# A change to a kernel

A Trainium2 kernel in Tile. Each change is traced through the code before it is run; then its result is given, and at the end why.

## The inputs

The reference program's inputs, by name, type and shape:

~~~text
L0_attn_x: float32 [8, 1024, 256]
L0_attn_W_kv_down: float32 [256, 128]
L0_attn_W_k_up: float32 [128, 256]
L0_attn_W_v_up: float32 [128, 256]
L0_attn_W_q: float32 [256, 256]
L0_attn_W_q_rope: float32 [256, 32]
L0_attn_W_k_rope: float32 [128, 32]
L0_attn_W_o: float32 [256, 256]
L0_ffn_wqkv: float32 [2, 256, 1536]
L0_ffn_q_scale: float32 [2, 64]
L0_ffn_k_scale: float32 [2, 64]
L0_ffn_wo: float32 [2, 512, 256]
L0_ffn_ln_g: float32 [2, 256]
L0_ffn_ln_b: float32 [2, 256]
L0_ffn_w1: float32 [2, 256, 1364]
L0_ffn_b1: float32 [2, 1364]
L0_ffn_w2: float32 [2, 682, 256]
L0_ffn_b2: float32 [2, 256]
~~~

## The kernel

This version passes the check below. Parts that the changes do not touch are left out, as marked.

~~~python
import itertools
import math
from contextlib import ExitStack
import numpy as np
import concourse.bass as bass
import concourse.tile as tile
from concourse import mybir
from concourse._compat import with_exitstack
from concourse.masks import make_identity
F32 = mybir.dt.float32
AF = mybir.ActivationFunctionType
ALU = mybir.AluOpType
AX = mybir.AxisListType
PSUM = bass.MemoryType.PSUM
P = 128
D = 256
T = 1024
NT = T // P
EPS = 1e-5
MASKED = 1e30
TOP = 3e38
NH, HD, DR = 16, 16, 32
NPAIR = NH // 2
KD = HD + DR
# ... lines 25 to 29 left out
DEPTH, HEADS, DH, WINDOW = 2, 8, 64, 128
# ... lines 31 to 34 left out
CH = 512
# ... lines 36 to 38 left out
        self.nc, self.pattern, self.n = nc, pattern, 0
# ... lines 40 to 74 left out
):
    nc = tc.nc
    B = x.shape[0]
    const = ctx.enter_context(tc.tile_pool(name="const", bufs=1))
    dram = ctx.enter_context(tc.tile_pool(name="dram", bufs=1, space=bass.MemoryType.DRAM))
    ident = const.tile([P, P], F32, name="ident")
    make_identity(nc, ident)
    half = const.tile([P, 16], F32, name="half")
# ... lines 83 to 106 left out
                ps = psum.tile([P, 512], F32, tag="mm", name=f"psn{b}_{g}_{c}")
# ... lines 108 to 110 left out
    def mla(ctx: ExitStack, verdict):
        wp = ctx.enter_context(tc.tile_pool(name="w_mla", bufs=1))
        p1 = ctx.enter_context(tc.tile_pool(name="p1", bufs=1))
# ... lines 114 to 116 left out
        late = ctx.enter_context(tc.tile_pool(name="late", bufs=1))
        small = ctx.enter_context(tc.tile_pool(name="small1", bufs=2))
        pscore = ctx.enter_context(tc.tile_pool(name="pscore", bufs=2, space=PSUM))
        pacc = ctx.enter_context(tc.tile_pool(name="pacc", bufs=1, space=PSUM))
        psum = ctx.enter_context(tc.tile_pool(name="psum1", bufs=2, space=PSUM))
        of = (even, odd)
# ... lines 123 to 156 left out
        for dst, src, plain in ((wqr, wqrope, (1, 1, 0, 0)), (wkr, wkrope.unsqueeze(1), (1, 0, 1, 0))):
# ... lines 158 to 177 left out
        vs = []
# ... lines 179 to 183 left out
        ers = [late.tile([P, 1280 + 2048 * c], F32, name=f"er{c}") for c in range(2)]
        most = wp.tile([P, B * 12], F32, name="most")
        least = wp.tile([P, B * 12], F32, name="least")
        class Batch:
# ... lines 188 to 192 left out
            def statistics(self, n, part):
# ... lines 194 to 210 left out
                self.found.append((mv, rstd))
            def normalise(self, n, part):
                mv, rstd = self.found[n]
                if part == 0:
                    if n == 0:
                        self.xn = []
                    self.xn.append(p1.tile([P, 4, D], F32, tag="xn", name=f"xn{self.b}_{n}", bufs=3))
                xn = self.xn[n]
                for i in (2 * part, 2 * part + 1):
                    nc.vector.tensor_scalar(
                        xn[:, i, :], self.x[:, 4 * n + i, :], mv[:, i, 0:1], rstd[:, i : i + 1],
                        ALU.subtract, ALU.mult,
                    )
            def turn(self, n):
                if n == 0:
                    self.xnT = p1.tile([P, 2, T], F32, tag="xnT", name=f"xnT{self.b}")
                for c in range(2):
                    ps = psum.tile([P, 512], F32, tag="mm", name=f"psn{self.b}_{n}_{c}")
# ... lines 229 to 231 left out
            def dense(self, name, ws, rhs, n, c):
                if c == 0:
                    self.sums[name, n] = psum.tile([P, 512], F32, tag="mm", name=f"{name}{self.b}_{n}")
                ps = self.sums[name, n]
                times(ps, ws[c], rhs[c][:, HALF[n]], c == 0, c == len(ws) - 1)
                return self.sums.pop((name, n)) if c == len(ws) - 1 else None
            def down(self, n, c):
                if n == c == 0:
                    self.xnc = [self.xnT[:, 0, :], self.xnT[:, 1, :]]
                    self.ckvT = p1.tile([P, T], F32, tag="ckvT", name=f"ckvT{self.b}")
# ... lines 242 to 244 left out
            def rope_q(self, n, c):
                if n == c == 0:
                    self.rq = p1.tile([P, T], F32, tag="rq", name=f"rq{self.b}")
                ps = self.dense("psrq", [wqr[:, 0, :], wqr[:, 1, :]], self.xnc, n, c)
                if ps is not None:
                    nc.vector.tensor_tensor(self.rq[:, HALF[n]], ps, tab[:, 0, HALF[n]], ALU.mult)
            def rope_k(self, n):
                if n == 0:
                    self.rk = p1.tile([P, T], F32, tag="rk", name=f"rk{self.b}")
                ps = self.dense("psrk", [wkr[:, 0, :]], [self.ckvT], n, 0)
                nc.vector.tensor_tensor(self.rk[:, HALF[n]], ps, tab[:, 1, HALF[n]], ALU.mult)
            def query(self, m, n, c):
                if m == 0 and n == 1 and c == 0:
                    self.q = of[self.b % 2].tile([P, 2, T], F32, tag="q", name=f"q{self.b}")
                ps = self.dense(f"psq{m}_", [wq[:, 0, m, :], wq[:, 1, m, :]], self.xnc, n, c)
                if ps is not None:
                    on_a(self.q[:, m, HALF[n]], ps)
            def keys(self, m, n):
                if n == 0:
                    if m == 0:
                        self.k = []
                    for e in range(2):
                        g = 2 * m + e
                        self.k.append(of[self.b % 2].tile([P, T], F32, tag=f"k{g}", name=f"k{self.b}_{g}"))
                ps = self.dense(f"psk{m}_", [wk[:, m, :]], [self.ckvT], n, 0)
                for e in range(2):
                    nc.scalar.activation(
                        self.k[2 * m + e][:, HALF[n]], ps, AF.Identity, scale=mask[:, e : e + 1]
                    )
            def value(self, g):
                self.v = vs[self.b % 2]
                ps = psum.tile([P, 512], F32, tag="mm", name=f"psv{self.b}_{g}")
# ... lines 277 to 283 left out
            def block(self, c, kb):
                q0 = max(c * 512, kb * P)
                w = (c + 1) * 512 - q0
# ... lines 287 to 291 left out
                return q0, w, ers[c][:, at : at + w]
            def rotary(self, c, kb):
                q0, w, er = self.block(c, kb)
                ps = psum.tile([P, 512], F32, tag="mm", name=f"psR{self.b}_{c}_{kb}")
                times(ps[:, :w], self.rk[:, kb * P : (kb + 1) * P], self.rq[:, q0 : q0 + w], True, True)
                n = 12 * self.b + 8 * (1 - c) + kb
                nc.scalar.activation(er, ps[:, :w], AF.Exp, scale=SCALE, accum_out=most[:, n : n + 1])
                nc.vector.tensor_reduce(least[:, n : n + 1], er, AX.X, ALU.min)
                if q0 == kb * P:
                    nc.gpsimd.affine_select(
                        out=er[:, :P], in_=er[:, :P], pattern=[[1, P]],
                        compare_op=ALU.is_ge, fill=0.0, base=0, channel_multiplier=-1,
                    )
            def start(self):
                b = self.b
                self.onat = late.tile([P, NT, NH, HD], F32, tag="onat", name=f"onat{b}")
                self.rs = small.tile([P, NT, NH], F32, tag="rs", name=f"rs{b}")
                self.acc = {}
            def scores(self, key, parts):
                two = [pscore.tile([P, 2, 512], F32, tag="sc", name=f"sc{self.b}_{key}_{i}") for i in range(2)]
                lo = 0
                for c, g, kb in parts:
                    q0, w, _ = self.block(c, kb)
                    for n in range(4):
                        rows = slice(32 * n, 32 * n + 32)
                        nc.tensor.matmul(
                            two[n // 2][:, n % 2, lo : lo + w], self.k[g][rows, kb * P : (kb + 1) * P],
                            self.q[rows, g // 2, q0 : q0 + w], start=True, stop=True,
                        )
                    lo += w
                pts = []
                for i, sc in enumerate(two):
                    pt = late.tile([P, 2, 512], F32, tag="pt", name=f"pt{self.b}_{key}_{i}", bufs=6)
                    nc.scalar.activation(pt, sc, AF.Exp, scale=SCALE)
                    pts.append(pt)
                return pts
            def turned(self, parts, pts):
# ... lines 329 to 333 left out
                er = er.unsqueeze(1)
                for pt in pts:
                    t = pt.rearrange("p j (s w) -> p (j s) w", w=w)
                    nc.vector.tensor_tensor(t, t, er.to_broadcast([P, 1024 // w, w]), ALU.mult)
            def values(self, parts, pts):
                lo, ended = 0, []
                for c, g, kb in parts:
                    q0, w, _ = self.block(c, kb)
                    if kb == 0:
                        self.acc[g] = pacc.tile([P, 512], F32, tag=f"acc{g % 2}", name=f"acc{self.b}_{c}_{g}")
                    for n in range(4):
                        h = 4 * g + n
                        nc.tensor.matmul(
                            self.acc[g][32 * n : 32 * n + 32, q0 - c * 512 :],
                            self.v[:, kb, h * VW : h * VW + 32], pts[n // 2][:, n % 2, lo : lo + w],
                            start=(kb == 0), stop=(kb == 4 * c + 3),
                        )
                    lo += w
                    if kb == 4 * c + 3:
                        oT = late.tile([P, 512], F32, tag="oaT", name=f"oaT{self.b}_{c}_{g}", bufs=2)
                        on_a(oT, self.acc.pop(g))
                        ended.append((c, g, oT))
                return ended
            def finished(self, c, g, oT):
                ps = psum.tile([P, 4, 4, 32], F32, tag="mm", name=f"pst{self.b}_{c}_{g}")
                for i in range(4):
                    flip(ps[:, i].rearrange("p h d -> p (h d)"), oT[:, i * P : (i + 1) * P])
                r = self.rs[:, 4 * c : 4 * c + 4, 4 * g : 4 * g + 4]
                nc.vector.reciprocal(r, ps[:, :, :, HD])
                nc.vector.tensor_tensor(
                    self.onat[:, 4 * c : 4 * c + 4, 4 * g : 4 * g + 4, :], ps[:, :, :, :HD],
                    r.unsqueeze(3).to_broadcast([P, 4, 4, HD]), ALU.mult,
                )
            def out_turn(self, t):
                if t == 4:
                    self.oTs, self.adds = {}, {}
                elif t == 0:
                    verdict(self.rs.rearrange("p t h -> p (t h)"), f"a{self.b}")
                ps = psum.tile([P, 4, P], F32, tag="mm", name=f"pso{self.b}_{t}")
                for i in range(4):
                    flat = self.onat[:, t + i // 2].rearrange("p h d -> p (h d)")
                    flip(ps[:, i, :], flat[:, (i % 2) * P : (i % 2 + 1) * P])
                self.oTs[t] = late.tile([P, 4, P], F32, tag="oT", name=f"oT{self.b}_{t}", bufs=2)
                on_a(self.oTs[t], ps)
            def out_add(self, t, i):
                if i == 0:
                    self.adds[t] = psum.tile([P, 2, D], F32, tag="mm", name=f"psx{self.b}_{t}")
                ps = self.adds[t]
                for c in range(2):
                    times(ps[:, i], self.oTs[t][:, 2 * i + c, :], wout[:, c, :], c == 0, c == 1)
                if i == 1:
                    del self.oTs[t], self.adds[t]
                    two = slice(t, t + 2)
# ... lines 387 to 389 left out
        def at(step, who, name, *args):
            beside.setdefault(step, []).append((who, name, args))
        for step, who, *what in (
            (0, 1, "load"), (0, 0, "query", 1, 1, 0), (0, 0, "query", 1, 1, 1),
            (1, 0, "value", 2),
            (2, 0, "keys", 1, 0),
            (3, 0, "keys", 1, 1), (3, 1, "statistics", 0, 0),
# ... lines 397 to 404 left out
            (12, 0, "rotary", 0, 2), (12, 1, "turn", 0), (12, 1, "normalise", 1, 0),
# ... lines 406 to 408 left out
            (16, 1, "turn", 1),
# ... lines 410 to 416 left out
            (24, 1, "keys", 0, 0), (24, 1, "value", 0),
            (25, 1, "value", 1),
            (26, 1, "keys", 0, 1),
# ... lines 420 to 428 left out
        ):
            at(step, who, *what)
        batches = [Batch(b) for b in range(B)]
        def do(b, step, only=(-1, 0, 1)):
            for who, name, args in beside.get(step, []):
                if who in only and 0 <= b + who < B:
                    getattr(batches[b + who], name)(*args)
        units = []
        for c in (1, 0):
            for g in (0, 2):
                k0 = 4 * c
                units += [[(c, i, kb)] for kb in range(k0 + 1) for i in (g, g + 1)]
                units.append([(c, g, k0 + 2), (c, g + 1, k0 + 2)])
                units += [[(c, i, k0 + 1), (c, i, k0 + 3)] for i in (g, g + 1)]
        for step in range(len(units)):
            do(-1, step)
        E = mybir.EngineType
        line, done = [], []
        with tc.manual_schedule(engines={E.PE, E.DVE, E.Activation, E.Pool}):
            for b in range(B + 1):
                for step in range(len(units) if b < B else 9):
                    if b < B:
                        if step == 0:
                            batches[b].start()
                        line.append((batches[b], units[step], batches[b].scores(step, units[step])))
                    if len(line) > 1 or b == B:
                        for bt, unit, pts in line[-2 : -1] if b < B else line[-1:] if step == 0 else []:
                            bt.turned(unit, pts)
                    ended = []
                    if len(line) > 2 or b == B and line:
                        bt, unit, pts = line.pop(0)
                        ended = [(bt, e) for e in bt.values(unit, pts)]
                    if done:
                        bt, e = done.pop(0)
                        bt.finished(*e)
                    done += ended
                    do(b, step)
        ok = small.tile([P, 2, B * 12], F32, tag="okr", name="okr", bufs=1)
        nc.vector.tensor_scalar(ok[:, 0, :], most, TURN, None, ALU.is_le)
        nc.vector.tensor_scalar(ok[:, 1, :], least, 1 / TURN, None, ALU.is_ge)
        verdict.add(ok.rearrange("p m n -> p (m n)"), "turn")
    ST = CH // P
    NF = HID // P
    FULL = NF * P
    REST = HID - FULL
    def local(ctx: ExitStack, verdict):
        wa = ctx.enter_context(tc.tile_pool(name="w_att", bufs=1))
        small = ctx.enter_context(tc.tile_pool(name="small3", bufs=4))
        px = ctx.enter_context(tc.tile_pool(name="l_x", bufs=3))
        pxT = ctx.enter_context(tc.tile_pool(name="l_xT", bufs=2))
# ... lines 479 to 485 stand in the diff
        ones = p1.tile([P, 32], F32, name="ones_l")
        nc.gpsimd.memset(ones, 1.0)
        rest_hid = p1.tile([P, CH], F32, name="rest_hid")
        nc.gpsimd.memset(rest_hid, 0.0)
        nc.gpsimd.memset(rest_hid[32:64], 1.0)
        stats = p1.tile([P, 2, B * DEPTH * NT], F32, name="stats")
        xs = [dram.tile([P, NT, D], F32, tag=f"xs{b}", name=f"xs{b}") for b in range(B)]
        ys = [dram.tile([T + 1, D], F32, tag=f"y{i}", name=f"y{i}") for i in range(3)]
        zero = p1.tile([1, P], F32, name="zero")
        nc.gpsimd.memset(zero, 0.0)
        for y in ys:
            nc.sync.dma_start(y[0:1, P:], zero)
        H = DH // 2
        def load_attention(l):
            w = {}
            w["qkv"] = wa.tile([P, 2, 3 * INNER], F32, tag="qkv", name=f"l_qkv{l}")
            nc.sync.dma_start(w["qkv"], wqkv[l].rearrange("(c p) e -> p c e", p=P))
            for name, src in (("cos", xpos_cos), ("sin", xpos_sin)):
                w[name] = wa.tile([P, NT, 2, DH], F32, tag=name, name=f"l_{name}{l}")
                nc.scalar.dma_start(w[name], src)
                f = wa.tile([P, 2, DH], F32, tag=f"f{name}", name=f"l_f{name}{l}")
                for i, sc_ in enumerate((q_scale, k_scale)):
# ... lines 508 to 512 left out
                nc.vector.tensor_tensor(
                    w[name], w[name], f.unsqueeze(1).to_broadcast([P, NT, 2, DH]), ALU.mult
                )
            return w
        def load_o(l):
            w = wa.tile([P, 4, D], F32, tag="o", name=f"l_o{l}")
            for g in range(2):
                for j in range(4):
                    h = 4 * g + j
                    nc.sync.dma_start(
                        w[32 * j : 32 * j + 32, 2 * g : 2 * g + 2],
                        wo[l, h * DH : (h + 1) * DH].rearrange("(a p) e -> p a e", a=2),
# ... lines 525 to 563 left out
        def load_x2(b, n):
            xt = p1.tile([P, ST, D], F32, tag="x2", name=f"x2_{b}_{n}")
# ... lines 566 to 578 left out
        def normalise(t, found):
            mv, rstd = found
            for i in range(ST):
                nc.vector.tensor_scalar(
                    t[:, i, :], t[:, i, :], mv[:, i, 0:1], rstd[:, i : i + 1], ALU.subtract, ALU.mult
                )
        def turn(dst, off, t, key, w=None):
            for c in range(2):
                ps = psum.tile([P, CH], F32, tag="mm", name=f"pst{key}_{c}")
                for i in range(ST):
                    nc.tensor.transpose(ps[:, i * P : (i + 1) * P], t[:, i, c * P : (c + 1) * P], ident)
                if w is None:
                    evac(dst[:, c, off : off + CH], ps)
                else:
                    nc.scalar.activation(
                        dst[:, c, off : off + CH], ps, AF.Identity, scale=w["gain"][:, c : c + 1],
                        bias=w["shift"][:, c : c + 1],
                    )
        def stream(b, l):
            xs_ = px.tile([P, NT, D], F32, tag="xs", name=f"xs{b}_{l}")
            parts = [slice(ST * n, ST * n + ST) for n in range(NCH)]
# ... lines 600 to 611 left out
            for n in range(NCH):
                turn(xT, 1 + n * CH, xs_[:, parts[n]], f"s{b}_{l}_{n}")
                yield xs_, xT
        qT = p1.tile([P, 4, T], F32, name="qT")
# ... lines 616 to 618 left out
        turns = itertools.cycle(pairs)
        class Pass:
            def __init__(self, n, l, b, w, x_, xT):
                self.n, self.l, self.b, self.w, self.x_, self.xT = n, l, b, w, x_, xT
                self.y = ys[n % 3]
                self.hs, self.rot, self.vs, self.kTs, self.pts, self.oTs = {}, {}, {}, {}, {}, {}
            def key(self, i):
                return f"{self.b}_{self.l}_{i}"
            def left(self, i):
                return (self.xT[:, 0, 1 + i * P : 1 + (i + 1) * P], self.xT[:, 1, i * P : (i + 1) * P])
            def qk(self, i):
                key, w = self.key(i), self.w
                A, S = w["cos"], w["sin"]
                qk = next(turns).rearrange("p (n j) (m d) -> p n (j m) d", n=2, d=DH)
                for n in range(2):
                    for c in range(2):
                        nc.tensor.matmul(
                            qk[:, n].rearrange("p h d -> p (h d)"), self.left(i)[c],
                            w["qkv"][:, c, n * INNER : (n + 1) * INNER], start=(c == 0), stop=(c == 1),
                        )
                sq = p1.tile([P, 2, HEADS, DH], F32, tag="sq", name=f"sq{key}")
                nc.scalar.activation(sq, qk, AF.Square)
                t1 = p1.tile([P, 2, HEADS, DH], F32, tag="t1", name=f"t1{key}", bufs=3)
                nc.vector.tensor_tensor(t1, qk, A[:, i].unsqueeze(2).to_broadcast([P, 2, HEADS, DH]), ALU.mult)
                t2 = p1.tile([P, 2, HEADS, DH], F32, tag="t2", name=f"t2{key}")
                for lo, hi in ((0, H), (H, 0)):
                    nc.vector.tensor_tensor(
                        t2[:, :, :, lo : lo + H], qk[:, :, :, hi : hi + H],
                        S[:, i, :, lo : lo + H].unsqueeze(2).to_broadcast([P, 2, HEADS, H]), ALU.mult,
                    )
                ss = small.tile([P, 2, HEADS], F32, tag="ss", name=f"ss{key}")
                nc.vector.tensor_reduce(ss, sq, AX.X, ALU.add)
                nc.vector.tensor_scalar(ss, ss, 1e-24, None, ALU.max)
                rn = small.tile([P, 2, HEADS], F32, tag="rn", name=f"rn{key}")
                rsqrt(rn.rearrange("p i h -> p (i h)"), ss.rearrange("p i h -> p (i h)"), 2 * HEADS)
                nc.gpsimd.tensor_tensor(t1, t1, t2, ALU.add)
                nc.gpsimd.tensor_tensor(t1, t1, rn.unsqueeze(3).to_broadcast([P, 2, HEADS, DH]), ALU.mult)
                self.rot[i] = t1
            def v(self, i):
                key = self.key(i)
                pv = psum.tile([P, INNER], F32, tag="mm", name=f"pv{key}")
                for c in range(2):
                    nc.tensor.matmul(
                        pv, self.left(i)[c], self.w["qkv"][:, c, 2 * INNER :], start=(c == 0), stop=(c == 1)
# ... lines 663 to 727 stand in the diff
                    oTs[i // 2] = p2.tile([P, 4, 2 * P], F32, tag="oT", name=f"oT{key}")
                at = self.n * NT + i
# ... lines 730 to 740 stand in the diff
                two = slice(2 * n, 2 * n + 2)
                ps = psum.tile([P, 2, D], F32, tag="mm", name=f"psw{key}_{n}")
                for i in range(2):
                    for c in range(4):
                        nc.tensor.matmul(
                            ps[:, i, :], oT[:, c, i * P : (i + 1) * P], self.w["o"][:, c, :],
                            start=(c == 0), stop=(c == 3),
                        )
                nc.vector.tensor_tensor(x_[:, two], ps, x_[:, two], ALU.add)
                rows = slice(2 * n * P, (2 * n + 2) * P)
                nc.sync.dma_start(y[rows, :P].rearrange("(t p) d -> p t d", p=P), x_[:, two, :P])
                rows = slice(2 * n * P + 1, (2 * n + 2) * P + 1)
                nc.sync.dma_start(y[rows, P:].rearrange("(t p) d -> p t d", p=P), x_[:, two, P:])
                m, o = divmod(2 * n + 2, ST)
                if o == 0:
                    self.hs[m - 1] = p2.tile([P, ST, D], F32, tag="h", name=f"h{key}_{m - 1}")
                    rows = slice((m - 1) * CH, m * CH)
                    nc.sync.dma_start(self.hs[m - 1], y[rows].rearrange("(t p) d -> p t d", p=P))
        passes = [(l, b) for l in range(DEPTH) for b in range(B)]
        made = {}
        chunks = [(n, m) for n in range(len(passes)) for m in range(NCH)]
        ds, found = {}, {}
        def look_at_chunk(k):
            if k < len(chunks):
                n, m = chunks[k]
                found[k] = statistics(made[n].hs[m], f"h{made[n].key(m)}")
        def norm_chunk(k):
            if k < len(chunks):
                n, m = chunks[k]
                normalise(made[n].hs[m], found.pop(k))
        def turn_chunk(k, w):
            if k < len(chunks):
                n, m = chunks[k]
                ds[k] = p2.tile([P, 2, CH], F32, tag="d", name=f"d{made[n].key(m)}")
                turn(ds[k], 0, made[n].hs.pop(m), f"h{made[n].key(m)}", w)
        def mlp():
# ... lines 777 to 783 left out
            for k, (q, n) in enumerate(chunks):
                l, b, x_ = made[q].l, made[q].b, made[q].x_
                key = made[q].key(n)
                d = ds.pop(k)
                def up(i):
                    ps = psum.tile([P, CH], F32, tag="mm", name=f"ag{key}_{i}")
# ... lines 790 to 792 left out
                hid = p1.tile([P, NF, CH], F32, tag="hid", name=f"hid{key}")
                for i in range(NF):
# ... lines 795 to 798 left out
                    nc.vector.scalar_tensor_tensor(
                        hid[:, i, :], a, w["b1"][:, 2 * i : 2 * i + 1], ge, ALU.add, ALU.mult
# ... lines 801 to 804 left out
                last = slice(2 * NF, 2 * NF + 1)
                nc.scalar.activation(
                    ge[:REST], both[64 : 64 + REST], AF.Gelu, bias=w["b1"][64 : 64 + REST, last]
                )
                nc.vector.scalar_tensor_tensor(
                    rest_hid[:REST], both[:REST], w["b1"][:REST, last], ge[:REST], ALU.add, ALU.mult
# ... lines 811 to 815 left out
                for g in range(ST // 2):
                    two = slice(ST * n + 2 * g, ST * n + 2 * g + 2)
                    ps = psum.tile([P, 2, D], F32, tag="mm", name=f"psy{key}_{g}")
                    for t in range(2):
                        cols = slice((2 * g + t) * P, (2 * g + t + 1) * P)
                        for i in range(NF + 1):
                            left = hid[:, i, cols] if i < NF else rest_hid[:, cols]
                            nc.tensor.matmul(ps[:, t, :], left, w["2"][:, i, :], start=(i == 0), stop=(i == NF))
                    nc.vector.tensor_tensor(x_[:, two], ps, x_[:, two], ALU.add)
                    part = slice(ST * n + 2 * g, ST * n + 2 * g + 2)
                    if l + 1 < DEPTH:
                        nc.sync.dma_start(xs[b][:, part], x_[:, part])
                    else:
                        rows = slice(n * CH + 2 * g * P, n * CH + (2 * g + 2) * P)
                        both = xt[:, 2 * g : 2 * g + 2]
                        nc.vector.tensor_tensor(both, x_[:, part], both, ALU.add)
                        nc.sync.dma_start(out[b, rows].rearrange("(t p) d -> p t d", p=P), both)
                    if g == 0:
                        norm_chunk(k + 1)
                        yield
                    else:
                        if k + 1 < len(chunks) and made[chunks[k + 1][0]].l > l:
                            w = load_mlp(l + 1)
                        turn_chunk(k + 1, w)
                yield
        LAG = 11
        windows = len(passes) * NT
        streams = {}
        def ahead(n):
            if n < len(passes):
                l, b = passes[n]
                if n not in streams:
                    streams[n] = stream(b, l)
                return next(streams[n])
        w = load_attention(0)
        for _ in range(3 + NCH):
            first = ahead(0)
        ready = {0: first}
# ... lines 854 to 864 stand in the diff
                n, i = divmod(step, NT)
                if step < windows and i == 0:
                    l, b = passes[n]
                    if n and b == 0:
                        o = w["o"]
                        w = load_attention(l)
                        w["o"] = o
                    made[n] = Pass(n, l, b, w, *ready.pop(n))
# ... lines 873 to 885 stand in the diff
                elif 0 <= j < windows - 1 and (j + 1) % (B * NT) == 0:
                    w["o"] = load_o(passes[(j + 1) // NT][0])
                if step >= LAG - 2:
                    next(units, None)
                if late:
                    each(step, "qk", 0)
                    each(step, "v", 0)
                if i >= NT - 5 and step < windows:
                    got = ahead(n + 1)
                    if got:
                        ready[n + 1] = got
            for _ in units:
                pass
        ok = p1.tile([P, 2, B * DEPTH * NT], F32, name="okl")
        for m, top in enumerate((HIGH, 1 / LOW)):
            nc.vector.tensor_scalar(ok[:, m, :], stats[:, m, :], top, None, ALU.is_le)
        verdict.add(ok.rearrange("p m n -> p (m n)"), "local")
    def general_mla(ctx: ExitStack):
        wp = ctx.enter_context(tc.tile_pool(name="w_mla", bufs=1))
        xp = ctx.enter_context(tc.tile_pool(name="x_mla", bufs=2))
        p1 = ctx.enter_context(tc.tile_pool(name="p1", bufs=1))
        p2 = ctx.enter_context(tc.tile_pool(name="p2", bufs=2))
        small = ctx.enter_context(tc.tile_pool(name="small1", bufs=4))
        psum = ctx.enter_context(tc.tile_pool(name="psum1", bufs=3, space=PSUM))
        evac = Evacuate(nc, "va")
        def load_x(b):
            xt = xp.tile([P, NT, D], F32, tag="x", name=f"x{b}")
            for g in range(2):
# ... lines 914 to 930 left out
        with nc.allow_non_contiguous_dma(reason="weights, once"):
            for c in range(2):
                rows = slice(c * P, (c + 1) * P)
                for j in range(2):
                    o = j * 64 + HD
                    nc.sync.dma_start(wqa[:, c, o : o + DR], W_q_rope[rows, :])
                    nc.sync.dma_start(wqb[:, c, o : o + HR], W_q_rope[rows, HR:])
                    nc.sync.dma_start(wqb[:, c, o + HR : o + DR], W_q_rope[rows, :HR])
# ... lines 939 to 962 left out
        nc.gpsimd.affine_select(
            out=mask[:, T - P :], in_=mask[:, T - P :], pattern=[[-1, P]], compare_op=ALU.is_ge,
            fill=MASKED, base=0, channel_multiplier=1,
        )
        def rope(dst, wa, wb, rhs, scale, name):
            k = len(rhs)
            for n in range(2):
                cols = slice(n * 512, (n + 1) * 512)
                parts = []
                for w, tab, s in ((wa, cosT, "a"), (wb, sinT, "b")):
                    ps = psum.tile([P, 512], F32, tag="mm", name=f"ps{name}{s}{n}")
# ... lines 974 to 976 left out
                    nc.vector.scalar_tensor_tensor(r, ps, scale, tab[:, cols], ALU.mult, ALU.mult)
                    parts.append(r)
                nc.gpsimd.tensor_tensor(dst[:, cols], parts[0], parts[1], ALU.add)
        for b in range(B):
            xnT = p2.tile([P, 2, T], F32, tag="xnT", name=f"xnT{b}")
            norm_transposed(xt, xnT, 0, p2, "xn", small, psum, evac, f"a{b}")
            ckvT = p2.tile([P, T], F32, tag="ckvT", name=f"ckvT{b}")
            for n in range(2):
                cols = slice(n * 512, (n + 1) * 512)
                ps = psum.tile([P, 512], F32, tag="mm", name=f"psc{b}_{n}")
                for c in range(2):
                    nc.tensor.matmul(ps, wkvd[:, c, :], xnT[:, c, cols], start=(c == 0), stop=(c == 1))
                evac(ckvT[:, cols], ps)
# ... lines 990 to 995 left out
            for g in range(NT // 2):
                ps = psum.tile([P, 512], F32, tag="mm", name=f"psv{b}_{g}")
# ... lines 998 to 1002 left out
                evac(v[:, 2 * g : 2 * g + 2, :].rearrange("p a d -> p (a d)"), ps)
            nxt = load_x(b + 1) if b + 1 < B else None
            onat = p1.tile([P, NT, D], F32, tag="onat", name=f"onat{b}")
            for pr in range(NPAIR):
                qp = p2.tile([P, T], F32, tag="qp", name=f"qp{b}_{pr}")
                kp = p2.tile([P, T], F32, tag="kp", name=f"kp{b}_{pr}")
                for n in range(2):
                    cols = slice(n * 512, (n + 1) * 512)
                    ps = psum.tile([P, 512], F32, tag="mm", name=f"psk{b}_{pr}_{n}")
                    nc.tensor.matmul(ps, wk[:, pr, :], ckvT[:, cols], start=True, stop=True)
                    nc.vector.tensor_tensor(kp[:, cols], ps, rk[:, cols], ALU.add)
                    ps = psum.tile([P, 512], F32, tag="mm", name=f"psq{b}_{pr}_{n}")
# ... lines 1015 to 1018 left out
                    nc.vector.scalar_tensor_tensor(qp[:, cols], ps, QS, rq[:, cols], ALU.mult, ALU.add)
                acc = psum.tile([P, NT, 2, HD], F32, tag="acc", name=f"acc{b}_{pr}", bufs=1)
                sums = small.tile([P, NT, 2], F32, tag="sums", name=f"sums{b}_{pr}")
                for qt in range(NT):
                    nk = (qt + 1) * P
                    scs = []
                    for j in range(2):
                        rows = slice(64 * j, 64 * j + KD)
                        sc = psum.tile([P, T], F32, tag="big", name=f"sc{b}_{pr}_{qt}_{j}", bufs=2)
                        for k0 in range(0, nk, 512):
                            k1 = min(nk, k0 + 512)
                            nc.tensor.matmul(
                                sc[:, k0:k1], qp[rows, qt * P : nk], kp[rows, k0:k1], start=True, stop=True
                            )
                        scs.append(sc)
                    for j, sc in enumerate(scs):
                        h = 2 * pr + j
                        key = f"{b}_{h}_{qt}"
                        pt = p2.tile([P, T], F32, tag="p", name=f"p{key}", bufs=3)
                        low = small.tile([P, 1], F32, tag="low", name=f"low{key}")
                        nc.vector.tensor_tensor_reduce(
                            out=pt[:, :nk], in0=sc[:, :nk], in1=mask[:, T - nk :], scale=1.0, scalar=TOP,
                            op0=ALU.add, op1=ALU.min, accum_out=low,
                        )
                        nc.scalar.activation(
                            pt[:, :nk], pt[:, :nk], AF.Exp, bias=low, scale=-1.0,
                            accum_out=sums[:, qt, j : j + 1],
                        )
                        for g0 in range(0, qt + 1, 4):
                            g1 = min(qt + 1, g0 + 4)
                            ps = psum.tile([P, 512], F32, tag="mm", name=f"pst{key}_{g0}")
                            for kb in range(g0, g1):
                                nc.tensor.transpose(
                                    ps[:, (kb - g0) * P : (kb - g0 + 1) * P],
                                    pt[:, kb * P : (kb + 1) * P], ident,
                                )
                            pT = p2.tile([P, 512], F32, tag="pT", name=f"pT{key}_{g0}", bufs=4)
                            evac(pT[:, : (g1 - g0) * P], ps[:, : (g1 - g0) * P])
                            for kb in range(g0, g1):
                                nc.tensor.matmul(
                                    acc[:, qt, j, :], pT[:, (kb - g0) * P : (kb - g0 + 1) * P],
                                    v[:, kb, h * HD : (h + 1) * HD], start=(kb == 0), stop=(kb == qt),
                                )
                rs = small.tile([P, NT, 2], F32, tag="rs", name=f"rs{b}_{pr}")
                nc.vector.reciprocal(rs, sums)
                nc.vector.tensor_tensor(
                    onat[:, :, pr * 2 * HD : (pr + 1) * 2 * HD].rearrange("p t (j d) -> p t j d", j=2),
                    acc, rs.unsqueeze(3).to_broadcast([P, NT, 2, HD]), ALU.mult,
                )
            for t in range(NT):
                ps = psum.tile([P, 512], F32, tag="mm", name=f"pso{b}_{t}")
                for c in range(2):
                    nc.tensor.transpose(ps[:, c * P : (c + 1) * P], onat[:, t, c * P : (c + 1) * P], ident)
                oT = p2.tile([P, 2, P], F32, tag="oT", name=f"oT{b}_{t}")
                evac(oT.rearrange("p c t -> p (c t)"), ps[:, :D])
                ps = psum.tile([P, 512], F32, tag="mm", name=f"psx{b}_{t}")
# ... lines 1075 to 1080 left out
    def load_layer(l, wf):
# ... lines 1082 to 1109 left out
        W.append(w)
    def load_tables(wf, tmp):
        raw = {}
        for name, src in (("cos", xpos_cos), ("sin", xpos_sin)):
            raw[name] = tmp.tile([P, NT, 2, DH], F32, name=f"x{name}")
            nc.sync.dma_start(raw[name], src)
        H = DH // 2
        for l in range(DEPTH):
            s = tmp.tile([P, 2, DH], F32, name=f"sc{l}")
            r = tmp.tile([P, 2, DH], F32, name=f"scr{l}")
# ... lines 1120 to 1123 left out
            for name, f in (("cos", s), ("sin", r)):
                W[l][name] = wf.tile([P, NT, 2, DH], F32, name=f"{name}{l}")
                nc.vector.tensor_tensor(
                    W[l][name], raw[name], f.unsqueeze(1).to_broadcast([P, NT, 2, DH]), ALU.mult
                )
    def general_local(ctx: ExitStack):
        p1 = ctx.enter_context(tc.tile_pool(name="f1", bufs=1))
        p2 = ctx.enter_context(tc.tile_pool(name="f2", bufs=2))
        p3 = ctx.enter_context(tc.tile_pool(name="f3", bufs=3))
        small = ctx.enter_context(tc.tile_pool(name="small2", bufs=4))
        psum = ctx.enter_context(tc.tile_pool(name="psum2", bufs=3, space=PSUM))
        evac = Evacuate(nc, "va")
        mask = p1.tile([P, 2, WINDOW], F32, name="mask2")
        nc.gpsimd.memset(mask, 0.0)
        nc.gpsimd.affine_select(
            out=mask[:, 0, :], in_=mask[:, 0, :], pattern=[[1, WINDOW]], compare_op=ALU.is_ge,
            fill=MASKED, base=0, channel_multiplier=-1,
        )
        nc.gpsimd.affine_select(
            out=mask[:, 1, :], in_=mask[:, 1, :], pattern=[[-1, WINDOW]], compare_op=ALU.is_ge,
            fill=MASKED, base=0, channel_multiplier=1,
        )
        ones = p1.tile([P, P], F32, name="ones")
        nc.gpsimd.memset(ones, 1.0)
        mean = p1.tile([P, P], F32, name="mean")
# ... lines 1149 to 1157 left out
        def window(l, b, w, xT, before):
# ... lines 1159 to 1161 left out
            qk = psum.tile([P, 2, HEADS, DH], F32, tag="big", name=f"qk{key}", bufs=2)
# ... lines 1163 to 1168 left out
            pv = psum.tile([P, INNER], F32, tag="mm", name=f"pv{key}")
# ... lines 1170 to 1174 left out
            evac(v, pv)
            qn = p2.tile([P, 2, HEADS, DH], F32, tag="qn", name=f"qn{key}")
# ... lines 1177 to 1182 left out
            nc.vector.tensor_tensor(qn, qk, rn.unsqueeze(3).to_broadcast([P, 2, HEADS, DH]), ALU.mult)
            rot = p2.tile([P, 2, HEADS, DH], F32, tag="rot", name=f"rot{key}")
            nc.gpsimd.tensor_tensor(
                rot, qn, A[:, w].unsqueeze(2).to_broadcast([P, 2, HEADS, DH]), ALU.mult
# ... lines 1187 to 1196 left out
            for i, pool in ((0, p2), (1, p3)):
                ps = psum.tile([P, 4, P], F32, tag="mm", name=f"psq{key}_{i}")
                flat = rot[:, i].rearrange("p h d -> p (h d)")
                for c in range(4):
                    nc.tensor.transpose(ps[:, c, :], flat[:, c * P : (c + 1) * P], ident)
                t = pool.tile([P, 4, P], F32, tag="qT" if i == 0 else "kT", name=f"qkT{key}_{i}")
                evac(t, ps)
                qkT.append(t)
            qT, kT = qkT
            blocks = [(0, *before)] if before else []
            blocks.append((1, kT, v))
            first = blocks[0][0]
            acc = psum.tile([P, HEADS, DH], F32, tag="acc", name=f"acc{key}", bufs=1)
            sums = small.tile([P, HEADS], F32, tag="wsums", name=f"sums{key}")
            for g in range(2):
                sc = psum.tile([P, 4, 2, WINDOW], F32, tag="big", name=f"sc{key}_{g}", bufs=2)
                pt = p2.tile([P, 4, 2, WINDOW], F32, tag="p", name=f"p{key}_{g}")
                for i in range(4):
                    h = 4 * g + i
                    rows = slice(64 * (h % 2), 64 * (h % 2) + DH)
# ... lines 1217 to 1231 left out
                    ps = psum.tile([P, 4, P], F32, tag="mm", name=f"pst{key}_{g}_{i0}")
# ... lines 1233 to 1243 left out
            rs = small.tile([P, HEADS], F32, tag="wrs", name=f"rs{key}")
# ... lines 1245 to 1255 left out
                    ps = psum.tile([P, 4, P], F32, tag="mm", name=f"pso{b}_{l}_{n}_{i}")
# ... lines 1257 to 1261 left out
                    ps = psum.tile([P, CH], F32, tag="mm", name=f"psw{b}_{l}_{n}_{m}")
# ... lines 1263 to 1275 left out
                mu = psum.tile([P, CH], F32, tag="mm", name=f"mu{key}")
# ... lines 1277 to 1283 left out
                var = psum.tile([P, 4], F32, tag="mm", name=f"var{key}")
# ... lines 1285 to 1297 left out
                rb = psum.tile([P, CH], F32, tag="mm", name=f"rb{key}")
# ... lines 1299 to 1320 left out
                    ps = psum.tile([P, CH], F32, tag="mm", name=f"psy{key}_{o}")
# ... lines 1322 to 1338 left out
                ps = psum.tile([P, 2, D], F32, tag="mm", name=f"psf{b}_{g}")
# ... lines 1340 to 1379 left out
    with tc.tile_pool(name="psum_v", bufs=1, space=PSUM) as psum:
        ps = psum.tile([1, 1], F32, name="psbad")
        nc.tensor.matmul(ps, bad, column, start=True, stop=True)
        nc.vector.tensor_copy(count, ps)
    taken = nc.values_load(count[0:1, 0:1], min_val=0, max_val=P)
    with tc.If(taken > 0):
        with ExitStack() as one:
            general_mla(one)
        with ExitStack() as weights:
# ... lines 1389 to 1391 left out
            with tc.tile_pool(name="rawtables", bufs=1) as tmp:
# ... lines 1393 to 1395 left out
def _tables():
# ... lines 1397 to 1404 left out
    one, other = cos[HD : HD + DR], sin[HD : HD + DR]
    turns = np.stack([np.concatenate([one, one, other, other]), np.concatenate([one, other, one, other])], 1)
# ... lines 1407 to 1409 left out
    base = ((i + f(0.4 * DH)) / f(1.4 * DH)).astype(f).astype(np.float64)
    scale = base[None, :] ** ((t.astype(np.float64) - T // 2) / (WINDOW // 2))[:, None]
# ... lines 1412 to 1414 left out
    both = []
# ... lines 1416 to 1426 left out
def _build(inputs):
    import concourse.bacc as bacc
    nc = bacc.Bacc("TRN2", target_bir_lowering=False, num_devices=1)
    arrays, args = {}, []
    for name, a in [(n, inputs[n]) for n in _INS] + list(_tables().items()):
        a = np.ascontiguousarray(a)
        arrays[f"in_{name}_dram"] = a
        args.append(
            nc.dram_tensor(f"in_{name}_dram", a.shape, mybir.dt.from_np(a.dtype), kind="ExternalInput").ap()
        )
    shape = arrays["in_L0_attn_x_dram"].shape
    args.append(nc.dram_tensor("out_0_dram", shape, F32, kind="ExternalOutput").ap())
# ... lines 1439 to 1446 left out
~~~

## The check

Each version is built for the chip and then run in the instruction-level simulator with its race detector on. The run must end, and the outputs must be finite and agree with the reference within bounds. A version can fail by a data race, a semaphore race, a deadlock, NaN or inf, wrong values, a read of memory that it has not written, or a refusal by the build. The simulator fills memory that was never written with NaN and refuses most reads of bytes that still belong to an earlier tile. Tile gives a tile its slot at its first write; tiles of one tag take their slots in the order in which the code first writes them, while other ready work may be reordered; a deadlock over slots is found when the kernel is built. The race detector takes semaphore waits and drains, with what follows from them, as order. Queue order serves between TensorE's matmuls and transposes, except in the row-tile case below; on another engine it does not order a compute instruction's write after an earlier compute instruction's read, whatever the distance. It also counts as data races, when nothing orders them, two engines on one PSUM bank and 32-partition quadrant, reads included; two matmuls from different row tiles of one tiling mode into one bank and quadrant; and two Pool instructions in which different Q7 cores both read or both write the same 16 partitions, the cores being counted from each operand's start partition. A wait on an engine's compute instruction covers its earlier compute instructions. Most reads of SBUF or PSUM bytes last written under another tensor's name are refused, padding included.

## Change 1, to the kernel above

~~~diff
--- before.py
+++ after.py
@@ -479,7 +479,7 @@
         p1 = ctx.enter_context(tc.tile_pool(name="l1", bufs=1))
         p2 = ctx.enter_context(tc.tile_pool(name="l2", bufs=2))
         ppair = [ctx.enter_context(tc.tile_pool(name="pair0", bufs=1, space=PSUM))]
-        psum = ctx.enter_context(tc.tile_pool(name="psum3", bufs=3, space=PSUM))
+        psum = ctx.enter_context(tc.tile_pool(name="psum3", bufs=2, space=PSUM))
         ppair.append(ctx.enter_context(tc.tile_pool(name="pair1", bufs=1, space=PSUM)))
         pacc = ctx.enter_context(tc.tile_pool(name="pacc3", bufs=1, space=PSUM))
         evac = Evacuate(nc, "a")
@@ -663,65 +663,77 @@
                     )
                 self.vs[i] = p1.tile([P, INNER], F32, tag="v", name=f"v{key}", bufs=6)
                 evac(self.vs[i], pv)
-            def transposes(self, i):
+            def transposes(self, i, n):
                 key = self.key(i)
-                self.kTs[i] = p1.tile([P, 4, P], F32, tag="kT", name=f"kT{key}", bufs=2)
-                r = self.rot.pop(i)
-                for n, dst in ((0, qT[:, :, i * P : (i + 1) * P]), (1, self.kTs[i])):
-                    ps = psum.tile([P, 4, P], F32, tag="mm", name=f"psq{key}_{n}")
-                    flat = r[:, n].rearrange("p h d -> p (h d)")
-                    for c in range(4):
-                        nc.tensor.transpose(ps[:, c, :], flat[:, c * P : (c + 1) * P], ident)
-                    evac(dst, ps)
-            def scores(self, i):
+                if n == 0:
+                    dst = qT[:, :, i * P : (i + 1) * P]
+                else:
+                    dst = self.kTs[i] = p1.tile([P, 4, P], F32, tag="kT", name=f"kT{key}", bufs=2)
+                ps = psum.tile([P, 4, P], F32, tag="mm", name=f"psq{key}_{n}")
+                flat = self.rot[i][:, n].rearrange("p h d -> p (h d)")
+                for c in range(4):
+                    nc.tensor.transpose(ps[:, c, :], flat[:, c * P : (c + 1) * P], ident)
+                evac(dst, ps)
+                if n == 1:
+                    del self.rot[i]
+            def scores(self, i, g):
                 n = 2 if i + 1 < NT else 1
-                kT = self.kTs.pop(i)
-                self.pts[i] = []
-                for g in range(2):
-                    key = f"{self.key(i)}_{g}"
-                    flat = next(turns)
-                    for c in range(2):
-                        for j in range(2):
-                            rows = slice(64 * j, 64 * j + DH)
-                            for t in range(4):
-                                keys = slice(32 * t, 32 * t + 32)
-                                q0, q1 = 32 * t, min(32 * t + 32 + P, n * P)
+                kT = self.kTs[i]
+                if g == 0:
+                    self.pts[i] = []
+                key = f"{self.key(i)}_{g}"
+                flat = next(turns)
+                for c in range(2):
+                    for j in range(2):
+                        rows = slice(64 * j, 64 * j + DH)
+                        for t in range(4):
+                            keys = slice(32 * t, 32 * t + 32)
+                            q0, q1 = 32 * t, min(32 * t + 32 + P, n * P)
+                            nc.tensor.matmul(
+                                flat[keys, 2 * j + c, q0:q1], kT[rows, 2 * g + c, keys],
+                                qT[rows, 2 * g + c, i * P + q0 : i * P + q1], start=True, stop=True,
+                            )
+                pt = p1.tile([P, 4, 2 * P], F32, tag="pt", name=f"pt{key}", bufs=5)
+                nc.scalar.activation(pt[:, :, : n * P], flat[:, :, : n * P], AF.Exp, scale=-1.0)
+                nc.gpsimd.affine_select(
+                    out=pt[:, :, :P], in_=pt[:, :, :P], pattern=[[0, 4], [1, P]],
+                    compare_op=ALU.is_ge, fill=0.0, base=0, channel_multiplier=-1,
+                )
+                if n == 2:
+                    nc.gpsimd.affine_select(
+                        out=pt[:, :, P:], in_=pt[:, :, P:], pattern=[[0, 4], [-1, P]],
+                        compare_op=ALU.is_ge, fill=0.0, base=0, channel_multiplier=1,
+                    )
+                self.pts[i].append(pt)
+            def values(self, i, turn):
+                vs, pts = self.vs, self.pts
+                if turn == 0:
+                    self.o = pacc.tile([P, 2, 4, P], F32, tag="acc", name=f"o{self.key(i)}")
+                own = [(i, 0, 0, P), (i, 0, P // 2 if i else 0, P)]
+                before = [(i - 1, P, 0, P // 2), (i - 1, P, 0, P)]
+                blocks = [own[:1] + before[:1], before[1:] + own[1:]] if i else [own[:1], own[1:]]
+                last = len(blocks[0]) - 1
+                for a in range(3):
+                    for n in range(last + 1):
+                        for j in range(4):
+                            for half in range(2):
+                                m, off, q0, q1 = blocks[half][n]
+                                g = half ^ turn
+                                h = 4 * g + j
+                                keys = slice(64 * half, 64 * half + 64)
+                                left = vs[m][keys, h * DH + a * 32 :][:, :32] if a < 2 else ones[keys]
                                 nc.tensor.matmul(
-                                    flat[keys, 2 * j + c, q0:q1], kT[rows, 2 * g + c, keys],
-                                    qT[rows, 2 * g + c, i * P + q0 : i * P + q1], start=True, stop=True,
+                                    self.o[32 * j : 32 * j + 32, g, a, q0:q1], left,
+                                    pts[m][g][keys, 2 * (j % 2) + j // 2, off + q0 : off + q1],
+                                    start=(turn == a == n == 0), stop=(turn == 1 and a == 2 and n == last),
                                 )
-                    pt = p1.tile([P, 4, 2 * P], F32, tag="pt", name=f"pt{key}", bufs=5)
-                    nc.scalar.activation(pt[:, :, : n * P], flat[:, :, : n * P], AF.Exp, scale=-1.0)
-                    nc.gpsimd.affine_select(
-                        out=pt[:, :, :P], in_=pt[:, :, :P], pattern=[[0, 4], [1, P]],
-                        compare_op=ALU.is_ge, fill=0.0, base=0, channel_multiplier=-1,
-                    )
-                    if n == 2:
-                        nc.gpsimd.affine_select(
-                            out=pt[:, :, P:], in_=pt[:, :, P:], pattern=[[0, 4], [-1, P]],
-                            compare_op=ALU.is_ge, fill=0.0, base=0, channel_multiplier=1,
-                        )
-                    self.pts[i].append(pt)
-            def values(self, i):
-                key, vs, pts, oTs = self.key(i), self.vs, self.pts, self.oTs
-                blocks = [(i - 1, P)] if i else []
-                blocks.append((i, 0))
-                o = pacc.tile([P, 2, 2, P], F32, tag="acc", name=f"o{key}")
-                s = psum.tile([P, 2, P], F32, tag="mm", name=f"s{key}")
-                for g in range(2):
-                    for a in range(3):
-                        for m, off in blocks:
-                            for j in range(4):
-                                h = 4 * g + j
-                                rows = slice(32 * j, 32 * j + 32)
-                                if a < 2:
-                                    left = vs[m][:, h * DH + a * 32 : h * DH + a * 32 + 32]
-                                nc.tensor.matmul(
-                                    o[rows, g, a, :] if a < 2 else s[rows, g, :],
-                                    left if a < 2 else ones,
-                                    pts[m][g][:, 2 * (j % 2) + j // 2, off : off + P],
-                                    start=(m == blocks[0][0]), stop=(m == i),
-                                )
+                if turn == 1:
+                    self.divide(i)
+                    if i:
+                        del vs[i - 1], pts[i - 1]
+            def divide(self, i):
+                key, oTs, o = self.key(i), self.oTs, self.o
+                s = o[:, :, 2, :]
                 rs = p2.tile([P, 2, P], F32, tag="lrs", name=f"rs{key}")
                 nc.vector.reciprocal(rs, s)
                 if i % 2 == 0:
@@ -730,11 +742,9 @@
                 nc.vector.tensor_reduce(stats[:, 1, at : at + 1], s, AX.XY, ALU.add)
                 nc.vector.tensor_tensor(
                     oTs[i // 2][:, :, (i % 2) * P : (i % 2 + 1) * P].rearrange("p (g a) q -> p g a q", g=2),
-                    o, rs.unsqueeze(2).to_broadcast([P, 2, 2, P]), ALU.mult,
+                    o[:, :, :2, :], rs.unsqueeze(2).to_broadcast([P, 2, 2, P]), ALU.mult,
                 )
                 nc.vector.tensor_reduce(stats[:, 0, at : at + 1], rs, AX.XY, ALU.add)
-                if i:
-                    del vs[i - 1], pts[i - 1]
             def output(self, n):
                 oT = self.oTs.pop(n)
                 x_, y, key = self.x_, self.y, f"{self.b}_{self.l}"
@@ -854,11 +864,11 @@
         w["o"] = load_o(0)
         units = mlp()
         next(units)
-        def each(step, name, back):
+        def each(step, name, back, *args):
             j = step - back
             if 0 <= j < windows:
                 n, i = divmod(j, NT)
-                getattr(made[n], name)(i)
+                getattr(made[n], name)(i, *args)
         E = mybir.EngineType
         with tc.manual_schedule(engines={E.PE, E.DVE, E.Activation, E.Pool}):
             for step in range(windows + LAG):
@@ -873,13 +883,18 @@
                 late = step < windows and n and i == 0 and b == 0
                 if not late:
                     each(step, "qk", 0)
-                each(step, "transposes", 2)
+                each(step, "transposes", 2, 0)
+                if LAG <= step < windows + 2:
+                    next(units, None)
+                each(step, "values", 4, 0)
+                each(step, "scores", 3, 0)
+                each(step, "transposes", 2, 1)
                 if not late:
                     each(step, "v", 0)
-                if step >= LAG:
+                if step >= windows + 2:
                     next(units, None)
-                each(step, "values", 4)
-                each(step, "scores", 3)
+                each(step, "values", 4, 1)
+                each(step, "scores", 3, 1)
                 j = step - 6
                 if 0 <= j < windows and j % 2 == 0:
                     made[j // NT].output(j % NT // 2)
~~~

### Trace

1. Hunks in order.
- `psum3` goes from bufs=3 to bufs=2 (tag "mm").
- `transposes` and `scores` are split by `n` and `g`. Their bodies are unchanged.
- `values(i, turn)` is rewritten: accumulator `acc` is [P,2,4,P], 64-row operands, new start/stop flags, and the sums move from an "mm" tile into slot a=2.
- `divide` reads `o[:, :, 2, :]` and `o[:, :, :2, :]`. The `del` stays in `values`, after `self.divide(i)`.
- `each` passes `*args`.
- The step order is interleaved anew, and the `next(units)` conditions change.

2. PSUM banks. `qk` views a pair as [P,2,8,64] fp32, which is 4096 B, 2 banks, and `scores` indexes `flat[keys, 0..3, 0..256]`, the same size. Before: two pairs 4, "mm" 3, acc 2·2·128·4 = 2048 B, 1 bank, total 8. After: 4 + 2 + acc 2·4·128·4 = 4096 B, 2 banks, total 8. It fits. g=0 is the first bank and g=1 the second. Each output `[32 rows, g, a, q0:q1]` stays inside one bank. The lines creating `pairs` are left out.

3. Coverage of the blocks. `pt` has keys on partitions and 256 query columns. The first select keeps column ≥ partition, the second keeps column ≤ partition.
- i>0, half 0 (keys 0–63): n=0 is own, queries 0–128. n=1 is `before[:1]`, queries 0–64 at offset 128. Earlier-window keys 0–63 survive only for q ≤ 63, so nothing is dropped.
- i>0, half 1 (keys 64–127): n=0 is `before[1:]`, queries 0–128. n=1 is own, queries 64–128, and own keys ≥ 64 survive only for q ≥ 64.
- i=0: `last`=0, both halves cover 0–128, and half 1's columns below 64 are the select's zeros.
- `g = half ^ turn`: turn 0 gives (half 0, g 0) and (half 1, g 1). Turn 1 swaps them. Each g gets both halves.
The sum over keys is complete.

4. Do the start flags give correct sums? `start=(turn == a == n == 0)` is true for eight matmuls: j=0..3 in bank g=0 (half 0) and in bank g=1 (half 1). The Trainium skill, "PSUM — Partial Sum Buffer", states that a first matmul clears the written-bits of the whole bank on the quadrants it writes, and that a later matmul overwrites where a bit is clear and adds where it is set. Each (bank, quadrant j) gets exactly one clear, on its first write.
- Bank 0, quadrant j, turn 0: a=0, n=0 writes columns 0–128, and n=1 adds on 0–64. a=1, n=0 finds columns 128–256 clear and overwrites all 128, then n=1 adds. a=2 does likewise on 256–384.
- Bank 1: n=0 is the full `before` block, and n=1 adds on 64–128.
- Turn 1 finds all bits set and adds.
The full-width block always comes first. Slot a=3 is never written and `divide` reads only a=0..2. Accumulation is right.

5. Operand legality. `vs[m][keys, h*DH + a*32:][:, :32]` is [64,32], with the largest end at 7·64+32+32 = 512 = the width of 8 heads × 64. `ones[keys]` is [64,32] of a memset [P,32] tile. Both operands start at partition 0 or 64, and the output starts at 32j. `pts[i-1]` is read to column 256, and window i−1 < 7 always has n=2. Window 7 is read only below 128. All legal and written.

6. Row tiles within one turn. Half 0 (rows 0–63) and half 1 (rows 64–127) are different row tiles. Within a turn they write different banks, since `g = half ^ turn` differs. No collision inside a turn.

7. Row tiles across turns. Bank 0, quadrant j is written from row tile 0 in turn 0 and from row tile 64 in turn 1, same tiling mode, same tile `self.o`. Queue order does not serve here, so is there a semaphore chain between them? A chain needs a wait on a PE instruction at or after turn 0's last matmul, followed by a PE wait at or before turn 1.
- PE order in a step: `values(.,0)`, `scores(.,0)`, `transposes(.,1)`, `v`, possibly a unit, `values(.,1)`.
- With two "mm" slots, the chain forms when an allocation waits for the evacuation of a tile whose matmuls follow turn 0. Between the turns of an ordinary step only psq_1 and pv are allocated. psq_1 reuses a slot from before turn 0, and pv reuses the slot two allocations back, which also predates turn 0. Neither closes it.
- Other waits: `scores(.,0)` takes a pair last used by `scores(.,1)` of the previous step, `qk` holding the other. Its reader precedes turn 0. Turn 1 reads `pts[m]` and `vs[m]` made in earlier steps. `evac(dst, ps)` waits on psq_1, but the PE waits on that evacuation only at the next "mm" reuse, after turn 1.
- The intervening matmuls change tiling mode: `scores` uses 64×32 tiles, as `values` does, while the transposes and `v` use the full array. The Trainium skill does not say that a mode change orders two row tiles.

8. Run at both ends. The middle steps have the sequence of step 7 with full-array instructions between the turns. In the tail, step = windows+2 has no `transposes` and no `v`. Between the turns stand `scores(windows−1, 0)` and `next(units)`. At windows+3 only the unit stands there. The condition `step >= windows + 2` places a unit between the turns exactly where the transposes vanish, so some full-array matmul separates the turns in every step with values, provided the unit emits matmuls. The yields inside `mlp` are partly left out. Step 7 thus leaves no semaphore from the slot reuse, yet Tile itself sees a write-after-write on `self.o` and gives two TensorE instructions queue order only.

9. Turn 1 of window i to turn 0 of window i+1. The acc tag has bufs=1. The new tile's first write waits for the release, which follows `divide`'s DVE reads, which wait on turn 1. That semaphore chain orders these row tiles.

10. Slots. "pt" bufs=5: at step s, windows s−5 and s−4 hold 4, and `scores(s−3, 0)` takes the fifth. `scores(s−3, 1)` follows turn 1, which frees window s−5's two. "kT" bufs=2: kT[s−2] is written while kT[s−3] lives, and kT[s−4] was last read in step s−1. "t1" bufs=3: rot s, s−1, s−2 are live, and s−3 was freed last step. "v" bufs=6: s−5..s is 6. "mm" at 2: the up projection holds `a` and a gate tile together, at most two in the printed lines. The yields in lines 790–815 are left out, so whether a tile is held across a yield is not visible. `scores` reads qT window s−2, written by `transposes(.,0)` earlier in the step.

11. Weighing. Space, indices, flags and printed slot counts close. The open point is the pair of writes to one bank and quadrant from row tile 0 in turn 0 and row tile 64 in turn 1. No printed line yields a semaphore between them in an ordinary step. Only full-array matmuls in queue order separate them: turn 0 is ordered before `transposes(.,1)` and `v` by queue order, as these use one whole tile covering both row halves, and those before turn 1 by the same rule. That transitive order is what `each(step, "transposes", 2, 1)` supplies, and the tail unit supplies it afterwards. The forecast is a pass, with this access the riskiest and a data race the likeliest failure, then a slot deadlock on "mm".

Verdict before the run: it passes the check (chance of passing: 62 in 100).

### Result

The version failed with a data race.

~~~text
PsumBankConflict: PSUM bank conflict (core 0): PE WRITE(o0_0_0_8672) and the earlier PE WRITE(o0_0_0_8672) both use PSUM bank 7, partitions 0-31, and nothing orders them: the earlier instruction is PE instruction #4162 and engine PE is only synchronized with PE instructions through #4144. PSUM collision: two Tensor Engine matmuls from different row tiles (stationary operands at SBUF partitions 64 and 0, tiling mode 64x32) write the same PSUM bank quadrant (partitions 0-31 and 0-31) without ordering. The PE array runs different row tiles of one tiling mode concurrently; on trn2 this is NRT error 1004 (PSUM_COLLISION) at 4 or more fp32 columns per matmul and silently wrong sums at 1-2 columns.
Prior Instruction I-8690 :  PE Matmult out=[dt.float32@o0_0_0_8672_set+768:[[1024, 32], [1, 128]]] in=[dt.float32@pt0_0_0_1_8641_set+65536:[[1024, 64], [1, 128]], dt.float32@ones_l_8339_set+2048:[[32, 64], [1, 32]]] start_tensor_calc=False stop_tensor_calc=False tile_size=(64, 32) tile_position=(64, 0) 
Current Instruction I-8729 :  PE Matmult out=[dt.float32@o0_0_0_8672_set+512:[[1024, 32], [1, 128]]] in=[dt.float32@pt0_0_0_1_8641_set:[[1024, 64], [1, 128]], dt.float32@v0_0_0_8508_set+256:[[512, 64], [1, 32]]] start_tensor_calc=False stop_tensor_calc=False tile_size=(64, 32) tile_position=(0, 0) 
~~~

## Trying a fix

Step 7 found this: no semaphore links the turns. In window 0, +768 is turn 0's g=1, a=2 from row 64; +512 is turn 1's g=1, a=0 from row 0. The full-array work that step 11 trusted gives no order: #4144 precedes #4162. Rewriting `ones` between turns supplies the wait.

~~~diff
--- before.py
+++ after.py
@@ -714,5 +714,5 @@
                 blocks = [own[:1] + before[:1], before[1:] + own[1:]] if i else [own[:1], own[1:]]
                 last = len(blocks[0]) - 1
-                for a in range(3):
+                for a in ((0, 1, 2), (2, 0, 1))[turn]:
                     for n in range(last + 1):
                         for j in range(4):
@@ -726,7 +726,9 @@
                                     self.o[32 * j : 32 * j + 32, g, a, q0:q1], left,
                                     pts[m][g][keys, 2 * (j % 2) + j // 2, off + q0 : off + q1],
-                                    start=(turn == a == n == 0), stop=(turn == 1 and a == 2 and n == last),
+                                    start=(turn == a == n == 0), stop=(turn == 1 and a == 1 and n == last),
                                 )
-                if turn == 1:
+                if turn == 0:
+                    nc.gpsimd.memset(ones, 1.0)
+                else:
                     self.divide(i)
                     if i:
~~~

Turn 0 ends with matmuls that read `ones`, so the memset waits for them. Turn 1 now begins with a=2, which reads `ones`, so its first matmul waits for the memset and with it for all of turn 0. This holds at both ends too. Every written-bit is already set, so the new order still adds, and no space is taken. The build passed, so slots closed. A second race hidden in the reordered steps is the main risk. Chance of passing: 85 in 100.

The patched version passed the check.

The pass confirms that the memset, with a=2 first, links the turns: a cure, in the simulator only, as the patched version was not run on a chip. The loop order, the moved stop flag and the memset were not tested apart. "Every written-bit is already set" is too wide: slot a=3 is never written, and only the columns that turn 1 writes are set. Turn 1 already depended on Pool, which masks `pt`; given up is that it now also waits for the memset in Pool's queue.

## Why change 1 failed

The check's rule decides: between two matmuls from different row tiles of one tiling mode into one bank and quadrant, queue order does not serve, and only semaphore waits and drains, with what follows from them, count. The old `values` took all 128 rows as operands, so one row tile wrote each sum and queue order served. The Trainium skill, "PSUM — Partial Sum Buffer", states that TensorE writes from different row tiles of one tiling mode into one bank and quadrant raise a collision error when they run at the same time. The failing version was not run on a chip.

The trace in hindsight. Step 11 went wrong: "turn 0 is ordered before `transposes(.,1)` and `v` by queue order ... and those before turn 1 by the same rule." It assumed that queue order chains through full-array matmuls. The check's exception is stated for the two row-tile writers, and it grants "what follows from them" only to waits and drains.

Step 7 had already named the pair and found no semaphore chain. That was enough to forecast a data race, first met at loop step 4, where `each(step, "values", 4, 1)` runs for window 0.

Step 8's clause "some full-array matmul separates the turns" names a place in the queue, which is not order for the check. Step 1's "Their bodies are unchanged" is too wide, as `kT = self.kTs.pop(i)` became `kT = self.kTs[i]`; that played no part in the failure. The feared "mm" deadlock did not occur: the failing version built and ran, and the patched version keeps bufs=2.

To carry over. When a change splits matmuls into row tiles of one tiling mode that write the same PSUM bank and quadrant at different times, look between the two groups for a drain, or for a PE wait that traces back to a PE instruction at or after the first group's last write. Intervening matmuls in queue order do not count as order for the check.
